# A change to a kernel

A Trainium2 kernel in Tile for eight cores. Each change is traced through the code before it is run; then its result is given, and at the end why.

## The inputs

From the reference program:

~~~python
kernel_name = 'mk_seq_preln_d1_jaxref_r8_724a04'
_drawn_inputs = setup_float32
def setup_float32(seed: int=0):
    np.random.seed(seed)
    _w = jnp.asarray
    def _L0_attn_setup():
        import jax, jax.numpy as jnp
        import numpy as np
        B, S, D, H = (4, 1024, 128, 16)
        HD = D // H
        def elu_feature_map(x):
            return jax.nn.elu(x) + 1.0
        key = jax.random.key(0)
        k1, k2, k3 = jax.random.split(key, 3)
        x = jax.random.normal(k1, (B, S, D), dtype=jnp.float32)
        w_qkv = jax.random.normal(k2, (3 * D, D), dtype=jnp.float32) * D ** (-0.5)
        w_out = jax.random.normal(k3, (D, D), dtype=jnp.float32) * D ** (-0.5)
        return {'x': x, 'w_qkv': w_qkv, 'w_out': w_out}
    _L0_attn_in = _L0_attn_setup()
    def _L0_ffn_setup():
        import jax, jax.numpy as jnp
        import numpy as np
        import math
        B, S, H, I, E = (4, 256, 128, 512, 8)
        TOP_K = 2
        CAPACITY_FACTOR = 1.25
        key = jax.random.key(0)
        k1, k2, k3, k4, k5 = jax.random.split(key, 5)
        x = jax.random.normal(k1, (B, S, H), dtype=jnp.float32)
        W_router = jax.random.normal(k2, (E, H), dtype=jnp.float32) * (1.0 / math.sqrt(H))
        b_router = jnp.zeros((E,), dtype=jnp.float32)
        experts_inter = jax.random.normal(k3, (E, H, I), dtype=jnp.float32) * 0.02
        experts_out = jax.random.normal(k4, (E, I, H), dtype=jnp.float32) * 0.02
        return {'x': x, 'W_router': W_router, 'b_router': b_router, 'experts_inter': experts_inter, 'experts_out': experts_out}
    _L0_ffn_in = _L0_ffn_setup()
    _d = {'L0_attn_x': _L0_attn_in['x'], 'L0_attn_w_qkv': _L0_attn_in['w_qkv'], 'L0_attn_w_out': _L0_attn_in['w_out'], 'L0_ffn_W_router': _L0_ffn_in['W_router'], 'L0_ffn_b_router': _L0_ffn_in['b_router'], 'L0_ffn_experts_inter': _L0_ffn_in['experts_inter'], 'L0_ffn_experts_out': _L0_ffn_in['experts_out']}
    _x0 = _d['L0_attn_x']
    _d['L0_attn_x'] = jax.random.normal(jax.random.fold_in(jax.random.key(0), 1), (8, 1024, 128), dtype=_x0.dtype)
    del _x0
    return _d
def setup_float32(seed=0):
    import zlib
    import numpy as np
    out = dict(_drawn_inputs(seed))
    spreads = {'L0_ffn_b_router': (0.0, 0.8)}
    factors = {'L0_ffn_experts_inter': 2.682}
    for name, (base, spread) in spreads.items():
        noise = np.random.default_rng([zlib.crc32(name.encode()), seed]).standard_normal(out[name].shape)
        drawn = base * np.exp(spread * noise) if base else spread * noise
        out[name] = jnp.asarray(drawn.astype(out[name].dtype))
    for name, factor in factors.items():
        out[name] = (out[name] * factor).astype(out[name].dtype)
    return out
def setup_inputs():
    return {k: jnp.asarray(v).astype(jnp.bfloat16) for k, v in setup_float32(0).items()}
~~~

## The kernel

This version passes the check below.

~~~python
import concourse.bass as bass
import concourse.tile as tile
from concourse import mybir
from concourse.libnrt import PhysicalAddress, get_dma_mask_from_physical, logical_to_physical_core_id
BF = mybir.dt.bfloat16
F32 = mybir.dt.float32
ACTF = mybir.ActivationFunctionType
OP = mybir.AluOpType
AX = mybir.AxisListType
P = 128
NT = 8
D = 128
E = 8
C = 4
CAP = 1280.0
SHARD = ("core_a", "core_b", "hbm")
GROUP = [list(range(8))]
def input_shard_spec():
    return {"L0_attn_x": (SHARD, None, None)}
def rank_phys(arm, rank):
    return logical_to_physical_core_id(arm.logical - arm.logical % 8 + rank)
def kernel(tc, ins, outs):
    nc = tc.nc
    x_in = ins["L0_attn_x"]
    wqkv_in = ins["L0_attn_w_qkv"]
    wout_in = ins["L0_attn_w_out"]
    wr_in = ins["L0_ffn_W_router"]
    br_in = ins["L0_ffn_b_router"]
    w1_in = ins["L0_ffn_experts_inter"]
    w2_in = ins["L0_ffn_experts_out"]
    out = outs[0]
    with (
        tc.tile_pool(name="const", bufs=1) as const,
        tc.tile_pool(name="act", bufs=1) as sb,
        tc.tile_pool(name="hid", bufs=6) as hid,
        tc.tile_pool(name="psum", bufs=1, space=bass.MemoryType.PSUM) as pp,
    ):
        x = sb.tile([P, NT, D], BF, name="x")
        xv = x_in[0].rearrange("(p j) d -> p j d", j=NT)
        nc.sync.dma_start(out=x[:, 0:4, :], in_=xv[:, 0:4, :])
        nc.scalar.dma_start(out=x[:, 4:8, :], in_=xv[:, 4:8, :])
        nc.scalar.preload_act_table_set("natural_log_exp_and_others")
        wq_nat = const.tile([P, 3, D], BF, name="wq_nat")
        nc.sync.dma_start(out=wq_nat[:], in_=wqkv_in.rearrange("(c p) d -> p c d", p=P))
        wo_nat = const.tile([P, D], BF, name="wo_nat")
        nc.sync.dma_start(out=wo_nat[:], in_=wout_in[:, :])
        wr_nat = const.tile([E, D], BF, name="wr_nat")
        nc.sync.dma_start(out=wr_nat[:], in_=wr_in[:, :])
        br = const.tile([P, E], BF, name="br")
        nc.sync.dma_start(out=br[:], in_=br_in[None, :].broadcast_to([P, E]))
        w1 = const.tile([P, E, 512], BF, name="w1")
        w2 = const.tile([P, E, C, D], BF, name="w2")
        for e in range(0, E, 2):
            nc.sync.dma_start(out=w1[:, e:e + 2, :], in_=w1_in[e:e + 2].rearrange("e d i -> d e i"))
            nc.sync.dma_start(out=w2[:, e:e + 2, :, :], in_=w2_in[e:e + 2].rearrange("e (p c) d -> p e c d", c=C))
        ones = const.tile([P, P], BF, name="ones")
        nc.vector.memset(ones[:], 1.0)
        eps = const.tile([P, 1], F32, name="eps")
        nc.vector.memset(eps[:], 1e-5)
        tiny = const.tile([P, 1], F32, name="tiny")
        nc.vector.memset(tiny[:], 1e-30)
        neg1 = const.tile([P, 1], F32, name="neg1")
        nc.vector.memset(neg1[:], -1.0)
        one8 = const.tile([E, 8], F32, name="one8")
        nc.vector.memset(one8[:], 1.0)
        ident = const.tile([P, P], BF, name="ident")
        nc.gpsimd.affine_select(out=ident[:], in_=ones[:], compare_op=OP.is_equal, fill=0.0, base=0,
                                pattern=[[-1, P]], channel_multiplier=1)
        cent = const.tile([P, P], BF, name="cent")
        bm = const.tile([P, 16, 8], BF, name="bm")
        nc.gpsimd.affine_select(out=bm[:], in_=ones[:].rearrange("p (a b) -> p a b", b=8), compare_op=OP.is_ge,
                                fill=0.0, base=0, pattern=[[-8, 16], [0, 8]], channel_multiplier=1)
        nc.gpsimd.affine_select(out=bm[:], in_=bm[:], compare_op=OP.is_ge, fill=0.0, base=7,
                                pattern=[[8, 16], [0, 8]], channel_multiplier=-1)
        bmf = bm[:].rearrange("p a b -> p (a b)")
        tri = const.tile([P, P], BF, name="tri")
        nc.gpsimd.affine_select(out=tri[:], in_=ones[:], compare_op=OP.is_gt, fill=0.0, base=0,
                                pattern=[[1, P]], channel_multiplier=-1)
        tie = const.tile([P, E], F32, name="tie")
        nc.gpsimd.iota(tie[:], pattern=[[-1, E]], base=0, channel_multiplier=0, allow_small_or_imprecise_dtypes=True)
        brt = const.tile([P, E], F32, name="brt")
        before = const.tile([E, 8], F32, name="before")
        nc.gpsimd.affine_select(out=before[:], in_=one8[:], compare_op=OP.is_gt, fill=0.0, base=0,
                                pattern=[[1, 8]], channel_multiplier=-1)
        mybefore = const.tile([E, P], F32, name="mybefore")
        sel9 = sb.tile([P, NT + 1, E], BF, name="sel9")
        nc.gpsimd.memset(sel9[:, 0, :], 0.0)
        pid = nc.vector.partition_id()
        order = tc.manual_schedule(engines={mybir.EngineType.PE, mybir.EngineType.Activation, mybir.EngineType.DVE})
        order.__enter__()
        acc = sb.tile([P, NT, D], F32, name="acc")
        xT2 = sb.tile([P, NT, P], BF, name="xT2")
        wrT = const.tile([P, E], BF, name="wrT")
        def bank(b, shape, dt, name):
            return pp.tile(shape, dt, name=name, offset=2048 * b)
        wT_ps = bank(0, [P, 3 * D + E], BF, "wT_ps")
        tp = [None, None]
        tp[0] = bank(1, [P, 4, P], BF, "tp0")
        k_ps = [bank(2, [P, 4, D], F32, "k0"), bank(3, [P, 4, D], F32, "k1")]
        q_ps = [bank(5, [P, 512], F32, "q0"), bank(6, [P, 512], F32, "q1")]
        xt_ps = [bank(4, [P, 4, P], F32, "xt0"), bank(7, [P, 4, P], F32, "xt1")]
        half = [slice(0, 4), slice(4, 8)]
        for t in (k_ps[0], k_ps[1], q_ps[0], q_ps[1]):
            nc.tensor.matmul(t[:], lhsT=ones[0:1, :], rhs=ones[0:1, None, :].broadcast_to([1, 4, P]), start=True,
                             stop=False)
        xh = sb.tile([P, NT, D], BF, name="xh")
        xT = sb.tile([P, NT, P], BF, name="xT")
        st = sb.tile([P, NT, 6], F32, name="st")
        mv = sb.tile([P, NT, 2], F32, name="mv")
        rs = sb.tile([P, NT], F32, name="rs")
        nb = sb.tile([P, NT], F32, name="nb")
        def rstd(mv, rs, sl):
            nc.scalar.activation(out=rs[:, sl], in_=mv[:, sl, 1], func=ACTF.Ln, bias=eps[:])
            nc.scalar.activation(out=rs[:, sl], in_=rs[:, sl], func=ACTF.Exp, scale=-0.5)
        def apply(h, engines):
            for k, eng in enumerate(engines):
                j = 4 * h + k
                if eng == "a":
                    nc.scalar.activation(out=xh[:, j, :], in_=x[:, j, :], func=ACTF.Identity,
                                         scale=rs[:, j:j + 1], bias=nb[:, j:j + 1])
                elif eng != " ":
                    (nc.vector if eng == "v" else nc.gpsimd).tensor_scalar(
                        out=xh[:, j, :], in0=x[:, j, :], scalar1=mv[:, j, 0:1], scalar2=rs[:, j:j + 1],
                        op0=OP.subtract, op1=OP.mult)
        mh = sb.tile([P, NT], BF, name="mh")
        ml = sb.tile([P, NT], BF, name="ml")
        mhf = sb.tile([P, NT], F32, name="mhf")
        def minus_mean(h):
            sl = half[h]
            nc.gpsimd.tensor_scalar(out=mh[:, sl], in0=mv[:, sl, 0], scalar1=-1.0, scalar2=None, op0=OP.mult)
            nc.gpsimd.tensor_tensor(out=mhf[:, sl], in0=mv[:, sl, 0], in1=mh[:, sl], op=OP.add)
            nc.gpsimd.tensor_scalar(out=ml[:, sl], in0=mhf[:, sl], scalar1=-1.0, scalar2=None, op0=OP.mult)
        def centre(h):
            for m in (mh, ml):
                for j in range(4):
                    nc.tensor.matmul(xt_ps[h][:, j, :], lhsT=m[:, 4 * h + j:4 * h + j + 1].broadcast_to([P, P]),
                                     rhs=ident[:], start=False, stop=False)
        def bn(js):
            for j in js:
                nc.vector.bn_stats(out=st[:, j, :], in_=x[:, j, :])
        def aggr(js):
            for j in js:
                nc.vector.bn_aggr(out=mv[:, j, :], in_=st[:, j, :])
        kf = sb.tile([P, NT, D], BF, name="kf")
        ke = sb.tile([P, NT, D], BF, name="ke")
        qT = sb.tile([P, 2, 512], BF, name="qT")
        qe = sb.tile([P, 2, 512], BF, name="qe")
        wT = const.tile([P, 3, D], BF, name="wT")
        wo = const.tile([P, 2, D], BF, name="wo")
        bn(range(4))
        aggr(range(4))
        rstd(mv, rs, half[0])
        minus_mean(0)
        for h in range(2):
            for j in range(4):
                nc.tensor.matmul(xt_ps[h][:, j, :], lhsT=x[:, 4 * h + j, :], rhs=ident[:],
                                 start=(j == 0), stop=False)
        for c in range(3):
            nc.tensor.transpose(wT_ps[:, c * D:(c + 1) * D], wq_nat[:, c, :], ident[:])
        nc.tensor.transpose(wT_ps[:, 3 * D:], wr_nat[:], ident[0:E, 0:E])
        bn(range(4, 7))
        nc.vector.scalar_tensor_tensor(out=nb[:, half[0]], in0=mv[:, half[0], 0], scalar=-1.0, in1=rs[:, half[0]],
                                       op0=OP.mult, op1=OP.mult)
        apply(0, "vvap")
        nc.scalar.copy(out=wT[:], in_=wT_ps[:, 0:3 * D].rearrange("p (c d) -> p c d", c=3))
        nc.scalar.copy(out=wrT[:], in_=wT_ps[:, 3 * D:])
        centre(0)
        bn([7])
        aggr(range(4, 8))
        rstd(mv, rs, half[1])
        for j in range(4):
            nc.tensor.transpose(tp[0][:, j, :], xh[:, j, :], ident[:])
        nc.vector.tensor_copy(out=xT[:, 0:4, :], in_=tp[0][:])
        apply(1, "vvvp")
        minus_mean(1)
        for j in range(4):
            nc.tensor.matmul(k_ps[0][:, j, :], lhsT=xT[:, j, :], rhs=wT[:, 1, :], start=False, stop=(j == 3))
        nc.tensor.matmul(q_ps[0][:], lhsT=wT[:, 0, :], rhs=xT[:, half[0], :], start=False, stop=True)
        def kexp(h):
            nc.scalar.activation(out=ke[:, half[h], :], in_=k_ps[h][:], func=ACTF.Exp, bias=neg1[:])
        def kfeat(h):
            nc.vector.scalar_tensor_tensor(out=kf[:, half[h], :], in0=ke[:, half[h], :], scalar=1.0,
                                           in1=k_ps[h][:], op0=OP.min, op1=OP.max)
        def qexp(h):
            nc.scalar.activation(out=qe[:, h, :], in_=q_ps[h][:], func=ACTF.Exp, bias=neg1[:])
        def qfeat(h):
            nc.vector.scalar_tensor_tensor(out=qT[:, h, :], in0=qe[:, h, :], scalar=1.0, in1=q_ps[h][:],
                                           op0=OP.min, op1=OP.max)
        kexp(0)
        kfeat(0)
        tp[1] = bank(0, [P, 4, P], BF, "tp1")
        for j in range(4):
            nc.tensor.transpose(tp[1][:, j, :], xh[:, 4 + j, :], ident[:])
        nc.scalar.copy(out=xT[:, 4:8, :], in_=tp[1][:])
        wo_ps = bank(1, [P, 2, D], F32, "wo_ps")
        nc.vector.tensor_scalar(out=cent[:], in0=ident[:], scalar1=1.0 / D, scalar2=None, op0=OP.subtract)
        nc.tensor.matmul(wo_ps[:, 0, :], lhsT=wo_nat[:], rhs=ident[:], start=True, stop=True)
        nc.tensor.matmul(wo_ps[:, 1, :], lhsT=wo_nat[:], rhs=cent[:], start=True, stop=True)
        nc.vector.tensor_copy(out=wo[:], in_=wo_ps[:])
        qexp(0)
        qfeat(0)
        for j in range(4):
            nc.tensor.matmul(k_ps[1][:, j, :], lhsT=xT[:, 4 + j, :], rhs=wT[:, 1, :], start=False, stop=(j == 3))
        nc.tensor.matmul(q_ps[1][:], lhsT=wT[:, 0, :], rhs=xT[:, half[1], :], start=False, stop=True)
        kexp(1)
        kfeat(1)
        qexp(1)
        gt_ps = bank(1, [P, D], F32, "gt_ps")
        ks_ps = bank(2, [P, 2, D], F32, "ks_ps")
        def ksum(js):
            for j in js:
                nc.tensor.matmul(ks_ps[:, 0, :], lhsT=kf[:, j, :], rhs=ones[:], start=(j == 0), stop=(j == NT - 1))
        def kx(js):
            for j in js:
                nc.tensor.matmul(gt_ps[:], lhsT=xh[:, j, :], rhs=kf[:, j, :], start=(j == 0), stop=(j == NT - 1))
        ksum(range(4))
        kx(range(4))
        ksum(range(4, 8))
        kx(range(4, 8))
        kvb = sb.tile([P, D], BF, name="kvb")
        ksb = sb.tile([P, D], BF, name="ksb")
        gt = sb.tile([P, D], BF, name="gt")
        nc.vector.tensor_mul(out=ksb[:], in0=ks_ps[:, 0, :], in1=bmf)
        qfeat(1)
        nc.scalar.copy(out=gt[:], in_=gt_ps[:])
        den_ps = [bank(0, [P, 512], F32, "den0"), bank(1, [P, 512], F32, "den1")]
        nc.tensor.matmul(den_ps[0][:], lhsT=ksb[:], rhs=qT[:, 0, :], start=True, stop=True)
        nc.tensor.matmul(ks_ps[:, 1, :], lhsT=gt[:], rhs=wT[:, 2, :], start=True, stop=True)
        nc.vector.tensor_mul(out=kvb[:], in0=ks_ps[:, 1, :], in1=bmf)
        nc.tensor.matmul(den_ps[1][:], lhsT=ksb[:], rhs=qT[:, 1, :], start=True, stop=True)
        num_ps = [bank(2, [P, 512], F32, "num0"), bank(3, [P, 512], F32, "num1")]
        den = sb.tile([P, 2, 512], F32, name="den")
        aT = sb.tile([P, NT, P], BF, name="aT")
        y_ps = [bank(5, [P, 4, D], F32, "y0"), bank(6, [P, 4, D], F32, "y1")]
        for h in range(2):
            nc.tensor.matmul(num_ps[h][:], lhsT=kvb[:], rhs=qT[:, h, :], start=True, stop=True)
            nc.scalar.activation(out=den[:, h, :], in_=den_ps[h][:], func=ACTF.Ln, bias=tiny[:])
            nc.scalar.activation(out=den[:, h, :], in_=den[:, h, :], func=ACTF.Exp, scale=-1.0)
            nc.vector.scalar_tensor_tensor(out=aT[:, half[h], :].rearrange("p a b -> p (a b)"),
                                           in0=den[:, h, :], scalar=1e6, in1=num_ps[h][:],
                                           op0=OP.min, op1=OP.mult)
        centre(1)
        for h in range(2):
            nc.tensor.matmul(y_ps[h][:], lhsT=ident[:], rhs=x[:, half[h], :], start=True, stop=False)
        sq = sb.tile([P, NT, P], BF, name="sq")
        for h in range(2):
            nc.tensor.matmul(xt_ps[h][:], lhsT=wo[:, 1, :], rhs=aT[:, half[h], :], start=False, stop=True)
            if h == 0:
                nc.scalar.copy(out=xT2[:, half[h], :], in_=xt_ps[h][:])
            else:
                nc.vector.tensor_copy(out=xT2[:, half[h], :], in_=xt_ps[h][:])
            nc.vector.tensor_mul(out=sq[:, half[h], :], in0=xT2[:, half[h], :], in1=xT2[:, half[h], :])
            for j in range(4):
                nc.tensor.matmul(y_ps[h][:, j, :], lhsT=aT[:, 4 * h + j, :], rhs=wo[:, 0, :], start=False,
                                 stop=(j == 3))
        nc.vector.tensor_copy(out=acc[:, half[0], :], in_=y_ps[0][:])
        tiles_of = [(0, 4), (4, 6), (6, 8)]
        y = [sb.tile([P, t1_ - t0_, D], BF, name=f"y{g}") for g, (t0_, t1_) in enumerate(tiles_of)]
        units = [(e, g) for g in range(len(tiles_of)) for e in range(E)]
        hts, ops = {}, {}
        gate = sb.tile([P, NT, E], F32, name="gate")
        nrelu, nop = [0], [0]
        def hp_tile():
            nrelu[0] += 1
            return bank(2 * (nrelu[0] % 2), [P, 1024], F32, f"hp{nrelu[0]}")
        def small(shape, name):
            return bank(4, shape, F32, name)
        def layer1(u, part, dve_every=6):
            e, g = units[u]
            t0_, t1_ = tiles_of[g]
            n = (t1_ - t0_) * P
            if part == 0:
                hts[u] = hid.tile([P, C, n], BF, name=f"ht{u}", tag="ht")
            ht = hts[u]
            if n <= 256:
                if part:
                    return
                c0, step, pitch = 0, 4, n
            else:
                c0, step, pitch = 2 * part, 2, 512
            hp = hp_tile()
            hv = hp[:, 0:step * pitch].rearrange("p (k n) -> p k n", k=step)[:, :, 0:n]
            for k in range(step):
                nc.tensor.matmul(hv[:, k, :], lhsT=w1[:, e, c0 + k:512:C], rhs=xT2[:, t0_:t1_, :],
                                 start=True, stop=True)
            if dve_every is None:
                late.append((ht[:, c0:c0 + step, :], hv))
            elif dve_every and nrelu[0] % dve_every == 0:
                nc.vector.tensor_scalar(out=ht[:, c0:c0 + step, :], in0=hv, scalar1=0.0, scalar2=None, op0=OP.max)
            else:
                nc.scalar.activation(out=ht[:, c0:c0 + step, :], in_=hv, func=ACTF.Relu)
        late = []
        def relu1(u):
            o, i = late.pop(0)
            nc.scalar.activation(out=o, in_=i, func=ACTF.Relu)
        def layer2(u, part):
            e, g = units[u]
            t0_, t1_ = tiles_of[g]
            nt = t1_ - t0_
            if part == 0:
                ops[u] = bank(5 + nop[0] % 3, [P, nt, D], F32, f"op{u}")
                nop[0] += 1
            for j in range(0, nt // 2) if part == 0 else range(nt // 2, nt):
                for c in range(C):
                    nc.tensor.matmul(ops[u][:, j, :], lhsT=hts[u][:, c, j * P:(j + 1) * P], rhs=w2[:, e, c, :],
                                     start=(c == 0), stop=(c == C - 1))
        def combine(u):
            e, g = units[u]
            t0_, t1_ = tiles_of[g]
            for j in range(t1_ - t0_):
                jj = t0_ + j
                dst = y[g][:, j, :] if e == E - 1 else acc[:, jj, :]
                nc.vector.scalar_tensor_tensor(out=dst, in0=ops[u][:, j, :], scalar=gate[:, jj, e:e + 1],
                                               in1=acc[:, jj, :], op0=OP.mult, op1=OP.add)
        def bc(ap):
            return ap.broadcast_to([P, NT, E])
        lg = sb.tile([P, NT, E], F32, name="lg")
        top = sb.tile([P, NT, 8], F32, name="top")
        thr2 = sb.tile([P, NT, 1], F32, name="thr2")
        sel = sel9[:, 1:NT + 1, :]
        nsel = sb.tile([P, E], BF, name="nsel")
        rs2 = sb.tile([P, NT], F32, name="rs2")
        nc.vector.scalar_tensor_tensor(out=brt[:], in0=tie[:], scalar=4e-6, in1=br[:], op0=OP.mult, op1=OP.add)
        nc.vector.tensor_copy(out=mybefore[:], in_=before[:, bass.ds(pid, 1)].broadcast_to([E, P]))
        layer1(0, 0, 0)
        layer1(0, 1, None)
        lg_ps = small([P, NT, E + 1], "lg_ps")
        for j in range(NT):
            nc.tensor.matmul(lg_ps[:, j, 0:E], lhsT=xT2[:, j, :], rhs=wrT[:], start=True, stop=True)
            nc.tensor.matmul(lg_ps[:, j, E:E + 1], lhsT=sq[:, j, :], rhs=ones[:, 0:1], start=True, stop=True)
        nc.scalar.activation(out=rs2[:], in_=lg_ps[:, :, E], func=ACTF.Ln, scale=1.0 / D, bias=eps[:])
        nc.scalar.activation(out=rs2[:], in_=rs2[:], func=ACTF.Exp, scale=-0.5)
        relu1(0)
        rsb = rs2[:, :, None].broadcast_to([P, NT, E])
        nc.vector.tensor_tensor(out=lg[:], in0=lg_ps[:, :, 0:E], in1=rsb, op=OP.mult)
        nc.vector.tensor_tensor(out=lg[:], in0=lg[:], in1=brt[:, None, :].broadcast_to([P, NT, E]), op=OP.add)
        for j in range(NT):
            nc.vector.max(out=top[:, j, :], in_=lg[:, j, :])
        nc.vector.scalar_tensor_tensor(out=thr2[:], in0=top[:, :, 0:1], scalar=-87.3, in1=top[:, :, 1:2],
                                       op0=OP.add, op1=OP.max)
        nc.vector.tensor_tensor(out=sel, in0=lg[:], in1=bc(thr2[:]), op=OP.is_ge)
        with nc.allow_low_precision("counts up to 8 are exact"):
            nc.vector.tensor_reduce(out=nsel[:], in_=sel.rearrange("p j e -> p e j"), axis=AX.X, op=OP.add)
        layer1(1, 0, 0)
        layer2(0, 0)
        cnt_ps = small([P, E], "cnt_ps")
        nc.tensor.matmul(cnt_ps[0:1, :], lhsT=ones[:, 0:1], rhs=nsel[:], start=True, stop=True)
        cnt = sb.tile([1, E], F32, name="cnt")
        nc.vector.tensor_copy(out=cnt[:], in_=cnt_ps[0:1, :])
        nc.vector.tensor_copy(out=acc[:, half[1], :], in_=y_ps[1][:])
        allc = sb.tile([E, E], F32, name="allc")
        with tc.collective(replica_groups=GROUP, shared_outs=[allc[:]], sems=1) as cc:
            (recv,) = cc.sems
            n = cc.remote_dma_broadcast_einops(allc[:], cnt[:], remote_sem=recv, repeat="R p f -> S (R p) f")
            cc.wait_inc(recv, n if isinstance(n, int) else 16, acquire=[allc[:]])
        ex = sb.tile([P, NT, E], F32, name="ex")
        nc.vector.tensor_tensor(out=lg[:], in0=lg[:], in1=bc(top[:, :, 0:1]), op=OP.subtract)
        nc.scalar.activation(out=ex[:], in_=lg[:], func=ACTF.Exp)
        layer1(1, 1, 0)
        layer2(0, 1)
        layer1(2, 0, 0)
        pos_ps = small([P, NT, E], "pos_ps")
        nc.tensor.matmul(pos_ps[:], lhsT=tri[:], rhs=nsel[:, None, :].broadcast_to([P, NT, E]), start=True, stop=False)
        for k in range(NT - 1, 1, -1):
            nc.tensor.matmul(pos_ps[:, k:NT, :], lhsT=ident[:], rhs=sel[:, 0:NT - k, :], start=False, stop=False)
        nc.tensor.matmul(pos_ps[:], lhsT=ident[:], rhs=sel9[:, 0:NT, :], start=False, stop=True)
        ssum = sb.tile([P, NT, 1], F32, name="ssum")
        nc.vector.tensor_reduce(out=ssum[:, :, 0], in_=ex[:], axis=AX.X, op=OP.add)
        nc.vector.reciprocal(out=ssum[:], in_=ssum[:])
        nc.vector.tensor_tensor(out=ssum[:, :, 0], in0=ssum[:, :, 0], in1=rs2[:], op=OP.mult)
        nc.vector.tensor_tensor(out=ex[:], in0=ex[:], in1=sel, op=OP.mult)
        nc.vector.tensor_tensor(out=ex[:], in0=ex[:], in1=bc(ssum[:]), op=OP.mult)
        posx = sb.tile([P, NT, E], F32, name="posx")
        nc.vector.tensor_copy(out=posx[:], in_=pos_ps[:])
        layer2(1, 0)
        layer1(2, 1, 0)
        layer2(1, 1)
        layer1(3, 0, 0)
        base_ps = small([P, E], "base_ps")
        nc.tensor.matmul(base_ps[:], lhsT=mybefore[:], rhs=allc[:], start=True, stop=True)
        nc.vector.tensor_tensor(out=posx[:], in0=posx[:], in1=base_ps[:, None, :].broadcast_to([P, NT, E]), op=OP.add)
        nc.vector.scalar_tensor_tensor(out=gate[:], in0=posx[:], scalar=CAP, in1=ex[:], op0=OP.is_lt, op1=OP.mult)
        layer1(3, 1, 0)
        combine(0)
        combine(1)
        every = [sb.tile([P, 8, (t1_ - t0_) * D], BF, name=f"every{g}") for g, (t0_, t1_) in enumerate(tiles_of)]
        def to_rank0(cc, g):
            t0_, t1_ = tiles_of[g]
            recv = cc.sems[g]
            ov = out.rearrange("r (p j) d -> p r j d", j=NT)[:, :, t0_:t1_, :]
            for arm in tc.SwitchCoreId([mybir.EngineType.Pool, mybir.EngineType.SP], n=128):
                rank = arm.logical % 8
                phys = [rank_phys(arm, r) for r in range(8)]
                masks = [get_dma_mask_from_physical(phys[r], phys[0]) for r in range(8)]
                if rank:
                    to = PhysicalAddress.from_phys(phys[0])
                    cc.remote_dma(every[g][:, rank, :], y[g][:].rearrange("p j d -> p (j d)"), remote_sem=recv,
                                  pid=to.pnc, routing_id=to.rid, dma_engine_mask=masks[rank])
                else:
                    if g == 0:
                        cc.wait_entry_barrier(synchronizes=[t[:] for t in every])
                    cc.wait_inc(recv, sum(bin(m).count("1") for m in masks[1:]), acquire=[every[g][:]])
                    nc.sync.dma_start(out=ov[:, 0], in_=y[g][:])
                    nc.sync.dma_start(out=ov[:, 1:8].rearrange("p r j d -> p r (j d)"), in_=every[g][:, 1:8, :])
        with tc.collective(replica_groups=GROUP, shared_outs=[t[:] for t in every], sems=len(tiles_of)) as cc:
            for u in range(2, len(units)):
                for part in range(2):
                    if u + 2 < len(units):
                        layer1(u + 2, part)
                    layer2(u, part)
                combine(u)
                if u % E == E - 1:
                    to_rank0(cc, u // E)
        order.__exit__(None, None, None)
~~~

## The check

Each version is built for the chip and then run in the instruction-level simulator with its race detector on. The run must end, and the outputs must be finite and agree with the reference within bounds. A version can fail by a data race, a semaphore race, a deadlock, NaN or inf, wrong values, a read of memory that it has not written, or a refusal by the build. The simulator fills memory that was never written with NaN and refuses most reads of bytes that still belong to an earlier tile. Tile gives a tile its slot at its first write; tiles of one tag take their slots in the order in which the code first writes them, while other ready work may be reordered; a deadlock over slots is found when the kernel is built.

## Change 1, to the kernel above

~~~diff
--- before.py
+++ after.py
@@ -57,8 +57,6 @@
         nc.vector.memset(ones[:], 1.0)
         eps = const.tile([P, 1], F32, name="eps")
         nc.vector.memset(eps[:], 1e-5)
-        tiny = const.tile([P, 1], F32, name="tiny")
-        nc.vector.memset(tiny[:], 1e-30)
         neg1 = const.tile([P, 1], F32, name="neg1")
         nc.vector.memset(neg1[:], -1.0)
         one8 = const.tile([E, 8], F32, name="one8")
@@ -67,6 +65,7 @@
         nc.gpsimd.affine_select(out=ident[:], in_=ones[:], compare_op=OP.is_equal, fill=0.0, base=0,
                                 pattern=[[-1, P]], channel_multiplier=1)
         cent = const.tile([P, P], BF, name="cent")
+        nc.vector.tensor_scalar(out=cent[:], in0=ident[:], scalar1=1.0 / D, scalar2=None, op0=OP.subtract)
         bm = const.tile([P, 16, 8], BF, name="bm")
         nc.gpsimd.affine_select(out=bm[:], in_=ones[:].rearrange("p (a b) -> p a b", b=8), compare_op=OP.is_ge,
                                 fill=0.0, base=0, pattern=[[-8, 16], [0, 8]], channel_multiplier=1)
@@ -131,6 +130,7 @@
             nc.gpsimd.tensor_tensor(out=mhf[:, sl], in0=mv[:, sl, 0], in1=mh[:, sl], op=OP.add)
             nc.gpsimd.tensor_scalar(out=ml[:, sl], in0=mhf[:, sl], scalar1=-1.0, scalar2=None, op0=OP.mult)
         def centre(h):
+            minus_mean(h)
             for m in (mh, ml):
                 for j in range(4):
                     nc.tensor.matmul(xt_ps[h][:, j, :], lhsT=m[:, 4 * h + j:4 * h + j + 1].broadcast_to([P, P]),
@@ -150,7 +150,6 @@
         bn(range(4))
         aggr(range(4))
         rstd(mv, rs, half[0])
-        minus_mean(0)
         for h in range(2):
             for j in range(4):
                 nc.tensor.matmul(xt_ps[h][:, j, :], lhsT=x[:, 4 * h + j, :], rhs=ident[:],
@@ -161,18 +160,20 @@
         bn(range(4, 7))
         nc.vector.scalar_tensor_tensor(out=nb[:, half[0]], in0=mv[:, half[0], 0], scalar=-1.0, in1=rs[:, half[0]],
                                        op0=OP.mult, op1=OP.mult)
-        apply(0, "vvap")
+        apply(0, "vvav")
         nc.scalar.copy(out=wT[:], in_=wT_ps[:, 0:3 * D].rearrange("p (c d) -> p c d", c=3))
         nc.scalar.copy(out=wrT[:], in_=wT_ps[:, 3 * D:])
-        centre(0)
         bn([7])
         aggr(range(4, 8))
         rstd(mv, rs, half[1])
         for j in range(4):
             nc.tensor.transpose(tp[0][:, j, :], xh[:, j, :], ident[:])
         nc.vector.tensor_copy(out=xT[:, 0:4, :], in_=tp[0][:])
-        apply(1, "vvvp")
-        minus_mean(1)
+        nc.vector.scalar_tensor_tensor(out=nb[:, half[1]], in0=mv[:, half[1], 0], scalar=-1.0, in1=rs[:, half[1]],
+                                       op0=OP.mult, op1=OP.mult)
+        apply(1, "vvva")
+        nc.vector.scalar_tensor_tensor(out=brt[:], in0=tie[:], scalar=4e-6, in1=br[:], op0=OP.mult, op1=OP.add)
+        nc.vector.tensor_copy(out=mybefore[:], in_=before[:, bass.ds(pid, 1)].broadcast_to([E, P]))
         for j in range(4):
             nc.tensor.matmul(k_ps[0][:, j, :], lhsT=xT[:, j, :], rhs=wT[:, 1, :], start=False, stop=(j == 3))
         nc.tensor.matmul(q_ps[0][:], lhsT=wT[:, 0, :], rhs=xT[:, half[0], :], start=False, stop=True)
@@ -193,12 +194,12 @@
             nc.tensor.transpose(tp[1][:, j, :], xh[:, 4 + j, :], ident[:])
         nc.scalar.copy(out=xT[:, 4:8, :], in_=tp[1][:])
         wo_ps = bank(1, [P, 2, D], F32, "wo_ps")
-        nc.vector.tensor_scalar(out=cent[:], in0=ident[:], scalar1=1.0 / D, scalar2=None, op0=OP.subtract)
         nc.tensor.matmul(wo_ps[:, 0, :], lhsT=wo_nat[:], rhs=ident[:], start=True, stop=True)
         nc.tensor.matmul(wo_ps[:, 1, :], lhsT=wo_nat[:], rhs=cent[:], start=True, stop=True)
         nc.vector.tensor_copy(out=wo[:], in_=wo_ps[:])
         qexp(0)
         qfeat(0)
+        centre(0)
         for j in range(4):
             nc.tensor.matmul(k_ps[1][:, j, :], lhsT=xT[:, 4 + j, :], rhs=wT[:, 1, :], start=False, stop=(j == 3))
         nc.tensor.matmul(q_ps[1][:], lhsT=wT[:, 0, :], rhs=xT[:, half[1], :], start=False, stop=True)
@@ -234,26 +235,26 @@
         y_ps = [bank(5, [P, 4, D], F32, "y0"), bank(6, [P, 4, D], F32, "y1")]
         for h in range(2):
             nc.tensor.matmul(num_ps[h][:], lhsT=kvb[:], rhs=qT[:, h, :], start=True, stop=True)
-            nc.scalar.activation(out=den[:, h, :], in_=den_ps[h][:], func=ACTF.Ln, bias=tiny[:])
+            nc.scalar.activation(out=den[:, h, :], in_=den_ps[h][:], func=ACTF.Ln)
             nc.scalar.activation(out=den[:, h, :], in_=den[:, h, :], func=ACTF.Exp, scale=-1.0)
             nc.vector.scalar_tensor_tensor(out=aT[:, half[h], :].rearrange("p a b -> p (a b)"),
                                            in0=den[:, h, :], scalar=1e6, in1=num_ps[h][:],
                                            op0=OP.min, op1=OP.mult)
         centre(1)
-        for h in range(2):
+        sq = sb.tile([P, NT, P], BF, name="sq")
+        def x1t(h):
+            nc.tensor.matmul(xt_ps[h][:], lhsT=wo[:, 1, :], rhs=aT[:, half[h], :], start=False, stop=True)
+            nc.scalar.copy(out=xT2[:, half[h], :], in_=xt_ps[h][:])
+            nc.vector.tensor_mul(out=sq[:, half[h], :], in0=xT2[:, half[h], :], in1=xT2[:, half[h], :])
+        def x1(h):
             nc.tensor.matmul(y_ps[h][:], lhsT=ident[:], rhs=x[:, half[h], :], start=True, stop=False)
-        sq = sb.tile([P, NT, P], BF, name="sq")
-        for h in range(2):
-            nc.tensor.matmul(xt_ps[h][:], lhsT=wo[:, 1, :], rhs=aT[:, half[h], :], start=False, stop=True)
-            if h == 0:
-                nc.scalar.copy(out=xT2[:, half[h], :], in_=xt_ps[h][:])
-            else:
-                nc.vector.tensor_copy(out=xT2[:, half[h], :], in_=xt_ps[h][:])
-            nc.vector.tensor_mul(out=sq[:, half[h], :], in0=xT2[:, half[h], :], in1=xT2[:, half[h], :])
             for j in range(4):
                 nc.tensor.matmul(y_ps[h][:, j, :], lhsT=aT[:, 4 * h + j, :], rhs=wo[:, 0, :], start=False,
                                  stop=(j == 3))
-        nc.vector.tensor_copy(out=acc[:, half[0], :], in_=y_ps[0][:])
+            nc.vector.tensor_copy(out=acc[:, half[h], :], in_=y_ps[h][:])
+        x1t(0)
+        x1t(1)
+        order.__exit__(None, None, None)
         tiles_of = [(0, 4), (4, 6), (6, 8)]
         y = [sb.tile([P, t1_ - t0_, D], BF, name=f"y{g}") for g, (t0_, t1_) in enumerate(tiles_of)]
         units = [(e, g) for g in range(len(tiles_of)) for e in range(E)]
@@ -283,16 +284,10 @@
             for k in range(step):
                 nc.tensor.matmul(hv[:, k, :], lhsT=w1[:, e, c0 + k:512:C], rhs=xT2[:, t0_:t1_, :],
                                  start=True, stop=True)
-            if dve_every is None:
-                late.append((ht[:, c0:c0 + step, :], hv))
-            elif dve_every and nrelu[0] % dve_every == 0:
+            if dve_every and nrelu[0] % dve_every == 0:
                 nc.vector.tensor_scalar(out=ht[:, c0:c0 + step, :], in0=hv, scalar1=0.0, scalar2=None, op0=OP.max)
             else:
                 nc.scalar.activation(out=ht[:, c0:c0 + step, :], in_=hv, func=ACTF.Relu)
-        late = []
-        def relu1(u):
-            o, i = late.pop(0)
-            nc.scalar.activation(out=o, in_=i, func=ACTF.Relu)
         def layer2(u, part):
             e, g = units[u]
             t0_, t1_ = tiles_of[g]
@@ -320,17 +315,12 @@
         sel = sel9[:, 1:NT + 1, :]
         nsel = sb.tile([P, E], BF, name="nsel")
         rs2 = sb.tile([P, NT], F32, name="rs2")
-        nc.vector.scalar_tensor_tensor(out=brt[:], in0=tie[:], scalar=4e-6, in1=br[:], op0=OP.mult, op1=OP.add)
-        nc.vector.tensor_copy(out=mybefore[:], in_=before[:, bass.ds(pid, 1)].broadcast_to([E, P]))
-        layer1(0, 0, 0)
-        layer1(0, 1, None)
         lg_ps = small([P, NT, E + 1], "lg_ps")
         for j in range(NT):
             nc.tensor.matmul(lg_ps[:, j, 0:E], lhsT=xT2[:, j, :], rhs=wrT[:], start=True, stop=True)
             nc.tensor.matmul(lg_ps[:, j, E:E + 1], lhsT=sq[:, j, :], rhs=ones[:, 0:1], start=True, stop=True)
         nc.scalar.activation(out=rs2[:], in_=lg_ps[:, :, E], func=ACTF.Ln, scale=1.0 / D, bias=eps[:])
         nc.scalar.activation(out=rs2[:], in_=rs2[:], func=ACTF.Exp, scale=-0.5)
-        relu1(0)
         rsb = rs2[:, :, None].broadcast_to([P, NT, E])
         nc.vector.tensor_tensor(out=lg[:], in0=lg_ps[:, :, 0:E], in1=rsb, op=OP.mult)
         nc.vector.tensor_tensor(out=lg[:], in0=lg[:], in1=brt[:, None, :].broadcast_to([P, NT, E]), op=OP.add)
@@ -341,13 +331,10 @@
         nc.vector.tensor_tensor(out=sel, in0=lg[:], in1=bc(thr2[:]), op=OP.is_ge)
         with nc.allow_low_precision("counts up to 8 are exact"):
             nc.vector.tensor_reduce(out=nsel[:], in_=sel.rearrange("p j e -> p e j"), axis=AX.X, op=OP.add)
-        layer1(1, 0, 0)
-        layer2(0, 0)
         cnt_ps = small([P, E], "cnt_ps")
         nc.tensor.matmul(cnt_ps[0:1, :], lhsT=ones[:, 0:1], rhs=nsel[:], start=True, stop=True)
         cnt = sb.tile([1, E], F32, name="cnt")
         nc.vector.tensor_copy(out=cnt[:], in_=cnt_ps[0:1, :])
-        nc.vector.tensor_copy(out=acc[:, half[1], :], in_=y_ps[1][:])
         allc = sb.tile([E, E], F32, name="allc")
         with tc.collective(replica_groups=GROUP, shared_outs=[allc[:]], sems=1) as cc:
             (recv,) = cc.sems
@@ -356,9 +343,6 @@
         ex = sb.tile([P, NT, E], F32, name="ex")
         nc.vector.tensor_tensor(out=lg[:], in0=lg[:], in1=bc(top[:, :, 0:1]), op=OP.subtract)
         nc.scalar.activation(out=ex[:], in_=lg[:], func=ACTF.Exp)
-        layer1(1, 1, 0)
-        layer2(0, 1)
-        layer1(2, 0, 0)
         pos_ps = small([P, NT, E], "pos_ps")
         nc.tensor.matmul(pos_ps[:], lhsT=tri[:], rhs=nsel[:, None, :].broadcast_to([P, NT, E]), start=True, stop=False)
         for k in range(NT - 1, 1, -1):
@@ -372,17 +356,12 @@
         nc.vector.tensor_tensor(out=ex[:], in0=ex[:], in1=bc(ssum[:]), op=OP.mult)
         posx = sb.tile([P, NT, E], F32, name="posx")
         nc.vector.tensor_copy(out=posx[:], in_=pos_ps[:])
-        layer2(1, 0)
-        layer1(2, 1, 0)
-        layer2(1, 1)
-        layer1(3, 0, 0)
         base_ps = small([P, E], "base_ps")
         nc.tensor.matmul(base_ps[:], lhsT=mybefore[:], rhs=allc[:], start=True, stop=True)
         nc.vector.tensor_tensor(out=posx[:], in0=posx[:], in1=base_ps[:, None, :].broadcast_to([P, NT, E]), op=OP.add)
         nc.vector.scalar_tensor_tensor(out=gate[:], in0=posx[:], scalar=CAP, in1=ex[:], op0=OP.is_lt, op1=OP.mult)
-        layer1(3, 1, 0)
-        combine(0)
-        combine(1)
+        for h in range(2):
+            x1(h)
         every = [sb.tile([P, 8, (t1_ - t0_) * D], BF, name=f"every{g}") for g, (t0_, t1_) in enumerate(tiles_of)]
         def to_rank0(cc, g):
             t0_, t1_ = tiles_of[g]
@@ -403,12 +382,13 @@
                     nc.sync.dma_start(out=ov[:, 0], in_=y[g][:])
                     nc.sync.dma_start(out=ov[:, 1:8].rearrange("p r j d -> p r (j d)"), in_=every[g][:, 1:8, :])
         with tc.collective(replica_groups=GROUP, shared_outs=[t[:] for t in every], sems=len(tiles_of)) as cc:
-            for u in range(2, len(units)):
+            for part in range(4):
+                layer1(part // 2, part % 2, 0)
+            for u in range(len(units)):
                 for part in range(2):
                     if u + 2 < len(units):
-                        layer1(u + 2, part)
+                        layer1(u + 2, part, 6 if u > 2 else 0)
                     layer2(u, part)
                 combine(u)
                 if u % E == E - 1:
                     to_rank0(cc, u // E)
-        order.__exit__(None, None, None)
~~~

### Trace

1. Diff, hunk by hunk.
- `tiny` and its memset go.
- The `cent` write moves ahead of `manual_schedule`.
- `minus_mean(h)` moves inside `centre(h)` (`mh`, `ml`, `mhf`).
- `apply(0)` becomes "vvav" and `apply(1)` "vvva". `nb[:, half[1]]` is now written. `brt` and `mybefore` move up.
- `centre(0)` moves after `qfeat(0)` (bank 4).
- The denominator's Ln loses its bias.
- `x1t`/`x1` split the residual code: bank 4/7 to `xT2`, bank 5/6 to `acc`.
- `order.__exit__` moves to after `x1t(1)`.
- `late`/`relu1` go. The interleaved `layer1`/`layer2`/`combine` calls go, and the last loop starts at u=0 after four `layer1` calls.

2. Early `cent`. It reads `ident`, whose Pool `affine_select` stands two lines above. Both are SBUF, start at partition 0, and VectorE takes one input. The reader `rhs=cent[:]` comes much later. Tile tracks the read after write across engines.

3. `centre` and `minus_mean`. `minus_mean` is defined just above `centre`. For h=0 it reads `mv[:, 0:4, 0]`, written by `aggr(range(4))`; for h=1, columns 4..7 from `aggr(range(4, 8))`. Nothing rewrites `mv`. Each half of `mh` and `ml` has one writer, ahead of the matmuls that read it. Pool is not among the manually ordered engines, and the inputs are SBUF.
Is bank 4 still accumulating correctly? The `x` transposes put `start=(j == 0)` first and clear the bank; j=1..3 find clear bits and overwrite. The eight `centre(0)` matmuls add. No other tile is placed at bank 4 before `lg_ps`. `x1t(0)` adds `wo` with `stop=True`. The sum is the same.

4. `apply` letters. Half 0: j=0,1,3 on VectorE, j=2 on ScalarE with `nb[:, 2:3]`, written just before. Half 1: j=7 on ScalarE reads `nb[:, 7:8]`, written by the new `scalar_tensor_tensor` over `half[1]`, after `rstd(mv, rs, half[1])`. All eight `xh` columns have a writer. `scale*x + bias` equals (x−mean)·rstd.

5. Can the fixed orders of PE, ACT and DVE form a cycle? ACT: `rstd` 0, j=2, two weight copies, `rstd` 1, j=7, `kexp(0)`. DVE: bn 4..6, `nb` half 0, three applies, bn 7, aggr, `xT` copy, `nb` half 1, three applies, `brt`, `mybefore`, `kfeat(0)`. The `xT` copy needs PE's `tp0`, which needs `xh[2]` from ACT; that needs only `nb` half 0. `nb` half 1 needs ACT's `rstd` 1, which needs the earlier aggr and the `wT_ps` transposes that PE issues before `tp0`. `mybefore` and `brt` need Pool constants and the `br` DMA, none fed by these engines inside the ordered region. PE's `centre(0)` needs Pool, fed by the first aggr. Every edge points backwards.

6. Ln without `tiny`. Can its argument reach zero? `k_ps` starts at +1, so `kf` is max(k+1, min(exp(k),1)), always positive; `qT` likewise. `ksb` keeps the 8-row diagonal block through `bmf`, and each column's block includes positive terms, so each `den_ps` element sums eight positive products over 1024 tokens. 1e-30 was invisible beside that. The `Exp` calls already run without a bias operand.

7. `x1t(0)`, `x1t(1)`: `xT2` and `sq` halves are written before `lg_ps` and `layer1` read them. Both evacuations are on ScalarE, legal from PSUM. `y_ps` is first written in `x1`, after `q_ps` at banks 5 and 6 was read by `qfeat`. `acc` halves are both written there and read first by `combine(0)`.

8. From here Tile orders PE freely. In `layer2`, j=0 and j=1 share a bank. For u=0, `ht` chunks 0,1 are ready one relu before 2,3. If j=1's `start` were issued between j=0's c=1 and c=2, it would clear the whole 2 KiB bank's bits, as the Trainium skill says of `first_mm` in "PSUM — Partial Sum Buffer", and c=2 would overwrite. Tile keeps dependencies at bank level, and two TensorE instructions on one bank of a tensor get queue order, so j=1's `start` stays behind j=0's c=3. The same order holds `pos_ps`: its first matmul spans all of `[P, NT, E]`, as does its last, so the k=7..2 adds lie between them. Matmuls also complete in program order.

9. Can bank placement now lock up? `op0`, `op1`, `op2` take banks 5, 6, 7. If `op0` got bank 5 before `y0`, `combine(0)` would wait for `acc`, which needs `y0`. `x1` stands ahead of `layer1(0, ...)` in priority, and its inputs `x`, `ident`, `aT`, `wo` are ready before `xT2` is complete; `op0` must still pass through `layer1` and a relu. So `y0` and `y1` come first. `op2` at bank 7 waits for the `xT2` copy of `xt1`.

10. Bank 4: `lg_ps`, `cnt_ps`, `pos_ps`, `base_ps`. Could `base_ps` come before `pos_ps`? Its reader needs `posx`, copied from `pos_ps`, so that would be circular. `pos_ps` needs only `nsel`, `sel9`, `tri` and `ident`; `base_ps` needs `allc`, which follows `cnt`, the DMA and all peers. `pos_ps` is traced first and ready a remote DMA earlier.

11. Last loop. Four calls fill `ht0` and `ht1` through hp1..hp4 at banks 2-3, 0-1, 2-3, 0-1. u=0 writes `ht2` beside both parts of `layer2(0)`. Middle, u=14: `layer1(16, 0)` takes n=256, step 4, all 1024 columns; part 1 returns. Last: u=21 makes `ht23`; u=22, 23 only consume. Six `ht` slots cover the lookahead of two. `op3` needs bank 5, hence `combine(0)`, hence `gate`; no `gate` ancestor uses banks 5 to 7 or `ht`. `to_rank0` fires at u=7, 15, 23 on `cc.sems[0..2]`, as before.

12. Removed names: no call passes `None` now, and `late`, `relu1` and `tiny` have no remaining use. `order.__exit__` occurs once. Semaphore counts and masks are untouched.

13. Weighing: no certain fault was found. The riskiest access is `y0` at bank 5 against `op0` under free scheduling, closed by `x1(h)` being traced first with its inputs ready earlier; next is the shared-bank `start` in `layer2`, closed by queue order on one bank. The remaining doubt is a slot lock-up at build. The forecast is a pass.

Verdict before the run: it passes the check (chance of passing: 80 in 100).

### Result

The version passed the check.

## Why change 1 passed

A near version read memory that it had not written, or went out of bounds:

~~~text
concourse.bass_interp.WorkerFailure: Worker process crashed during simulation: 1 (exit code 1), 2 (exit code 1), 3 (exit code 1), 4 (exit code 1), 5 (exit code 1), 6 (exit code 1), 7 (exit code 1), 8 (exit code 1)
Worker 1 raised RuntimeError: Attempt to read data for sbuf tensor nb_177 (id: 34) accessed memory that's uninitialized
(The other workers' errors are in this exception's `raised`, and on stderr.)
~~~

From that version to this one:

~~~diff
--- before.py
+++ after.py
@@ -170,4 +170,6 @@
             nc.tensor.transpose(tp[0][:, j, :], xh[:, j, :], ident[:])
         nc.vector.tensor_copy(out=xT[:, 0:4, :], in_=tp[0][:])
+        nc.vector.scalar_tensor_tensor(out=nb[:, half[1]], in0=mv[:, half[1], 0], scalar=-1.0, in1=rs[:, half[1]],
+                                       op0=OP.mult, op1=OP.mult)
         apply(1, "vvva")
         nc.vector.scalar_tensor_tensor(out=brt[:], in0=tie[:], scalar=4e-6, in1=br[:], op0=OP.mult, op1=OP.add)
~~~

Change 1 turns the last letter of the second `apply` into "a", so tile j=7 is normalised on ScalarE by `nc.scalar.activation(out=xh[:, j, :], ... scale=rs[:, j:j + 1], bias=nb[:, j:j + 1])`. That call reads `nb[:, 7:8]`. Before the change the second half used "vvvp", whose branches take their scalars from `mv` and `rs`, not `nb`, so `nb` needed a writer for `half[0]` alone.

What keeps the version right is the added `nc.vector.scalar_tensor_tensor(out=nb[:, half[1]], ...)` directly ahead of `apply(1, "vvva")`. It covers columns 4 to 7, and its inputs exist: `mv` from `aggr(range(4, 8))`, `rs` from `rstd(mv, rs, half[1])`.

The near version lacks exactly that statement and keeps "vvva". All eight workers crashed, and worker 1 reports that reading sbuf tensor `nb_177` touched uninitialized memory. The message names the tensor but not the instruction; the only read of `nb` outside the written `half[0]` is the j=7 bias, so that is the read which failed.

The deciding rule is the check's own: a version can fail by a read of memory that it has not written. Sharing the tensor `nb` with an earlier write does not help, because other columns were written.

On a chip. No chip run of this version is shown, and a pass in the simulator leaves that open.

The trace in hindsight. The forecast was right. Step 4 decided it: it matched the j=7 ScalarE operand `nb[:, 7:8]` to the new write over `half[1]`, the line the near version lacks. Step 13 nevertheless named `y0` against `op0` at bank 5 as riskiest, not this read. Three other steps say too much. Step 6's "The `Exp` calls already run without a bias operand" holds for those in `rstd` and for the denominator, but `kexp` and `qexp` pass `bias=neg1[:]`. Step 7 has both `acc` halves first read by `combine(0)`, but that call reads tiles 0 to 3 only; the second half is first read by `combine(8)`. Step 11's "no `gate` ancestor uses banks 5 to 7" is false: `gate` descends from `q0` and `q1` at banks 5 and 6 and from `xt1` at bank 7, tiles that hold those banks before any `op` tile does. Step 9's ordering of `y0` before `op0`, and step 10's of `pos_ps` before `base_ps`, rested on an estimate of Tile's scheduling; the pass settles that this build found no lock-up. Step 6's positive denominator met no NaN in the simulator.

To carry over. When a per-tile engine letter changes so that a tile takes a branch with different operands, check that each operand's slice for that tile has a writer before it, not merely that the tensor was written somewhere.
